# A change to a kernel

A Trainium2 kernel in raw Bass. Each change is traced through the code before it is run; then its result is given, and at the end why.

## The inputs

From the reference program:

~~~python
kernel_name = 'mk_xattn_ffn_d1_seqx_r4_41db5a'
~~~

The reference program's inputs, by name, type and shape:

~~~text
x: float32 [8, 256, 256]
ctx_1024: float32 [8, 120, 256]
mask_SxS2_bk1: bool [256, 120]
mask_BxS2_bf0: bool [8, 120]
L0_xattn_Wq: float32 [256, 256]
L0_xattn_bq: float32 [256]
L0_xattn_Wk: float32 [256, 256]
L0_xattn_bk: float32 [256]
L0_xattn_Wv: float32 [256, 256]
L0_xattn_bv: float32 [256]
L0_xattn_Wo: float32 [256, 256]
L0_xattn_bo: float32 [256]
L0_ffn_router_w: float32 [256, 8]
L0_ffn_router_b: float32 [8]
L0_ffn_expert_w: float32 [8, 256, 256]
L0_ffn_expert_b: float32 [8, 256]
~~~

## The kernel

This version passes the check below. Parts that the changes do not touch are left out, as marked.

~~~python
from contextlib import ExitStack
import concourse.bass as bass
from concourse import mybir
F32 = mybir.dt.float32
F32R = mybir.dt.float32r
BF16 = mybir.dt.bfloat16
U8 = mybir.dt.uint8
U32 = mybir.dt.uint32
I32 = mybir.dt.int32
ALU = mybir.AluOpType
ACT = mybir.ActivationFunctionType
AX_X = mybir.AxisListType.X
P = 128
BIG = float(2 ** 100)
EPS = 1e-5
def xattn_moe_kernel(nc, x, ctx_in, attn_mask, key_mask, Wq, Wk, Wv, Wo, bq_bk, bv, bo,
                     router_w, router_b, expert_w, expert_b, out):
    B, T, D = x.shape
    S = key_mask.shape[0] - 8
    E = router_w.shape[1]
    H = 16
    DK = D // H
    SCALE = 1.0 / float(DK) ** 0.5
    KC = D // P
    TH = T // P
    G = 4
    NQ = H // G
    NP = TH * 2
# ... lines 29 to 48 stand in the diff
            return es.enter_context(nc.sbuf_tensor(name, shape, dt))
        def sem(name):
            return es.enter_context(nc.semaphore(name))
        identf = sb("identf", [P, P])
# ... lines 53 to 58 left out
        mhalf = sb("mhalf", [P, TH])
        w_nat = sb("w_nat", [P, 4, KC, D])
        e_nat = sb("e_nat", [P, E, D])
        eH = sb("eH", [P, KC, E, D], F32R)
        eL = sb("eL", [P, KC, E, D], F32R)
# ... lines 64 to 68 left out
        eb = sb("eb", [E, D])
# ... lines 70 to 73 left out
        xr = sb("xr", [P, NT, CW])
# ... lines 75 to 94 left out
        ou = sb("ou", [P, H // G, T])
        rd = sb("rd", [P, TH, H])
        on = sb("on", [P, TH, D])
# ... lines 98 to 118 stand in the diff
        trin = sb("trin", [P, E, E])
        sbk = sb("sbk", [P, E])
# ... lines 121 to 139 stand in the diff
        lg = sb("lg", [P, TH, E])
        mx8 = sb("mx8", [P, TH, 8])
        ix8 = sb("ix8", [P, TH, 8], U32)
        ixf = sb("ixf", [P, TH])
# ... lines 144 to 151 stand in the diff
        RT = ps[6]
        RTk = RT[:, :].rearrange("p (k t) -> p k t", k=KC)
        TRk = TR[:, :].rearrange("p (k t) -> p k t", k=KC)
        PJk = PJ[:, :].rearrange("p (k t) -> p k t", k=KC)
        OVg = OV[:, :].rearrange("p (g t) -> p g t", g=2)
# ... lines 157 to 182 stand in the diff
            return slice(TH * b, TH * b + TH)
        @block.sync
        def _(sp):
# ... lines 186 to 195 left out
            sp.dma_start(rb_b[:, :], router_b.partition_broadcast(P)).then_inc(s("d_bias"), 16)
            sp.dma_start(eb[:, :], expert_b).then_inc(s("d_bias"), 16)
            sp.dma_start(r_nat[:, :, :], router_w.rearrange("(k p) e -> p k e", p=P)).then_inc(s("d_bias"), 16)
            for b in range(2, B):
# ... lines 200 to 207 stand in the diff
            sp.wait_ge(s("v_eb"), 1)
            sp.dma_start(bias_d.rearrange("n e d -> e n d"), ebs[:, :, :].bitcast(F32)).then_inc(s("d_ebs"), 16)
# ... lines 210 to 233 stand in the diff
            pool.memset(identf[:, :], 0.0).then_inc(c, 1)
# ... lines 235 to 251 left out
            pool.affine_select(out=sel[:, :, :], in_=sel[:, :, :], compare_op=ALU.not_equal, fill=1.0,
                               base=0, pattern=[[-1, M0], [0, S]], channel_multiplier=1).then_inc(c, 1)
            def late_constants():
                n = s("c_late")
                pool.iota(iota8[:, :], pattern=[[1, E]], base=0, channel_multiplier=0,
                          allow_small_or_imprecise_dtypes=True).then_inc(n, 1)
                pool.memset(utri[:, :], 1.0).then_inc(n, 1)
                pool.memset(tri8[:, :, :], 1.0).then_inc(n, 1)
# ... lines 260 to 275 stand in the diff
                                   base=0, pattern=[[1, E], [-1, E]], channel_multiplier=0).then_inc(n, 1)
            def rsqrt1(b):
                pool.wait_ge(s("v_ve1"), b + 1)
                if b >= 1:
                    pool.wait_ge(s("v_xn"), b)
                pool.tensor_tensor(rs1[:, :], ve1[:, :], mhalf[:, :], ALU.pow).then_inc(s("g_r1"), 1)
            def add_bo(b):
                if b == 0:
                    pool.wait_ge(s("d_bias"), 16 * 5)
                pool.wait_ge(s("v_xn"), b + 1)
                pool.tensor_tensor(xr[:, tiles(b), 0:D], xr[:, tiles(b), 0:D], bo_b[:, :].unsqueeze(1).to_broadcast([P, TH, D]),
# ... lines 287 to 300 stand in the diff
                pool.indirect_dma_start(out_rows, bass.IndirectOffsetOnAxis(
                    ap=hb[:, j % HR, C_ID:C_ID + 1].bitcast(U32), axis=0), ob[:, j % HR, :], None,
                    bounds_check=B * T - 1, oob_is_err=False).then_inc(s(f"d_o{j % HR}"), 16)
# ... lines 304 to 306 left out
                pool.tensor_copy(eH[:, k, e0:e0 + 2, :], e_nat[:, e0:e0 + 2, :]).then_inc(s("g_eH"), 1)
# ... lines 308 to 314 left out
            for i in ITER:
                A, C = i + 2, i - 1
                if i == -1:
                    late_constants()
                if A + 1 < B:
                    rsqrt1(A + 1)
# ... lines 321 to 346 stand in the diff
        RTb = RT[:, 0:KC * T // 2].bitcast(BF16).rearrange("p (c t) -> p c t", c=KC)
        @block.tensor
        def _(pe):
            def three(out_ap, l, r):
                n = 0
                for k in range(KC):
                    for a, c in ((l[0], r[0]), (l[0], r[1]), (l[1], r[0])):
                        n += 1
                        t = pe.matmul(out_ap, a(k), c(k), start=(n == 1), stop=(n == 3 * KC))
                return t
            def turn4(bank, src):
                for k in range(KC):
                    for h in range(TH):
                        t = pe.transpose(bank[:, k, h * P:(h + 1) * P], src(h, k), identf[:, :])
                return t
# ... lines 362 to 439 left out
            def c_out_turn(b):
                pe.wait_ge(s("a_ov"), 2 * b + 2)
                for h, bank in enumerate((TR, PJ)):
                    if h == 0:
                        read("v_va", b + 3)
                    else:
                        read("v_x1", b - 1)
                        read("v_qL", b + 2)
                    for g in range(H // G):
                        t = pe.transpose(bank[:, g * P:(g + 1) * P], ou[:, g, h * P:(h + 1) * P], identf[:, :])
                    t.then_inc(s("p_ot"), 1)
            def c_norm_turn(b):
                pe.wait_ge(s("v_on"), TH * (b + 1))
                turn4(TRk, lambda h, k: on[:, h, k * P:(k + 1) * P]).then_inc(s("p_on"), 1)
            def c_project(b):
                pe.wait_ge(s("a_oT"), b + 1)
                if b == 0:
                    pe.wait_ge(s("d_w3"), 16)
                for h in range(TH):
                    t = full(PJk[:, h, :], lambda k: oT[:, k, h * P:(h + 1) * P], lambda k: w_nat[:, 3, k, :])
# ... lines 460 to 477 stand in the diff
            def r_ranks(b):
                pe.wait_ge(s("v_oh"), b + 1)
                if b >= 1:
                    pe.wait_ge(s("v_slot"), b)
# ... lines 482 to 526 stand in the diff
                    if m >= 2:
                        pe.wait_ge(s("v_by"), m - 1)
                    prod = PROD[m % 2].rearrange("p (o d) -> p o d", o=1)
                    pe.matmul(prod, oner[:, :], ebp[:, bass.ds(e, 1), :], start=True, stop=False)
                    for k in range(KC):
                        pe.matmul(prod, bH[:, m % 3, k, :], eH[:, k, bass.ds(e, 1), :], start=False, stop=False)
# ... lines 533 to 557 stand in the diff
            def keep_warm(n):
# ... lines 559 to 569 left out
            for i in ITER:
                A, M, C, R = i + 2, i + 1, i - 1, i - 2
                isA, isM, isS, isC, isR = (0 <= n < B for n in (A, M, i, C, R))
                for f in range(NF):
                    if f == 0:
                        if isS:
                            st(i, 0)
                        if i == -1:
                            mx(M, 0)
                            read("v_va", M)
                            a_keys(A)
# ... lines 581 to 589 stand in the diff
                            mx(M, 0)
                    if f == 3:
# ... lines 592 to 603 stand in the diff
                                pe.wait_ge(s("v_on"), TH * C + 2)
                            read("v_qL", M)
                            a_x_turn(A)
                    if f == 4:
                        if isS:
                            st(i, 1)
                        if i == -1:
# ... lines 611 to 625 stand in the diff
                    if f == 6:
# ... lines 627 to 675 stand in the diff
                    if b or e:
                        act.wait_ge(s("p_pv"), NQ * b + 2 * e - 1 + r // 2)
                    act.activation(pr[:, r, :, :], SC[r][0:S, :], ACT.Exp, scale=SCALE).then_inc(s("a_exp"), 1)
# ... lines 679 to 701 left out
            def gate_exp(b):
                act.wait_ge(s("v_lc"), b + 1)
                act.activation(le[:, :, :], lc[:, :, :], ACT.Exp).then_inc(s("a_le"), 1)
            def norm_high(b):
                act.wait_ge(s("p_on"), b + 1)
                if b >= 1:
                    act.wait_ge(s("p_op"), b)
                act.activation(oT[:, :, :], TR[:, :], ACT.Copy).then_inc(s("a_oT"), 1)
            def hidden_high(b):
                act.wait_ge(s("p_hT"), b + 1)
# ... lines 712 to 734 stand in the diff
                act.activation(kpf[:, :], kp8[:, :], ACT.Copy, scale=-BIG).then_inc(s("a_mk"), 1)
                act.wait_ge(s("a_mk"), 2)
                mask_table(0)
            def mask_table(b):
                act.activation(tT[:, b, :, :], amf[:, :].unsqueeze(1).to_broadcast([P, KC, T]), ACT.Identity,
                               bias=kpf[:, b:b + 1]).then_inc(s("a_tT"), 1)
# ... lines 741 to 770 left out
            for i in ITER:
                A, M, C, R = i + 2, i + 1, i - 1, i - 2
                isA, isM, isS, isC, isR = (0 <= n < B for n in (A, M, i, C, R))
                for f in range(NF):
# ... lines 775 to 788 stand in the diff
                            keys_masked_high(A)
# ... lines 790 to 796 stand in the diff
                        if i == -1:
# ... lines 798 to 803 left out
                    if f == 5:
                        if isR:
                            gate_exp(R)
                        if isC:
                            norm_high(C)
# ... lines 809 to 816 stand in the diff
                            max_copy(M)
# ... lines 818 to 821 left out
                        if A + 1 < B:
# ... lines 823 to 832 stand in the diff
            def link(ins):
                cnt[0] += 1
                ins.then_inc(s("dve"), 1)
                v.wait_ge(s("dve"), cnt[0])
# ... lines 837 to 892 left out
            def route_logits(b):
# ... lines 894 to 903 left out
                link(i)
                link(v.tensor_scalar(ixf[:, :], ix8[:, :, 0], float(E - 1), None, ALU.min))
# ... lines 906 to 936 stand in the diff
                link(v.tensor_tensor(trin[:, :, :], tri8[:, :, :], nblk[:, :].unsqueeze(1).to_broadcast([P, E, E]), ALU.mult))
                link(v.tensor_reduce(sbk[:, :], trin[:, :, :], AX_X, ALU.add))
# ... lines 939 to 953 stand in the diff
                for r in range(NP):
                    v.wait_ge(s("p_mx"), 2 * NP * b + NP * h + r + 1)
# ... lines 956 to 958 left out
            def normalise(b):
# ... lines 960 to 969 left out
            def residual(b):
                v.wait_ge(s("p_op"), b + 1)
                v.wait_ge(s("g_xbo"), b + 1)
                v.tensor_tensor(xr[:, tiles(b), 0:D], xr[:, tiles(b), 0:D], PJk, ALU.add).then_inc(s("v_x1"), 1)
                v.wait_ge(s("v_x1"), b + 1)
                if b >= 1:
                    v.wait_ge(s("g_r2"), b)
# ... lines 977 to 1014 stand in the diff
            ln1_apply(0)
            v.wait_ge(s("d_bqk"), 16)
# ... lines 1017 to 1022 left out
            for i in ITER:
                A, M, C, R = i + 2, i + 1, i - 1, i - 2
                isA, isM, isS, isC, isR = (0 <= n < B for n in (A, M, i, C, R))
                for f in range(NF):
                    if f == 0:
                        if i == -1:
                            maxima(M, 0)
# ... lines 1030 to 1067 stand in the diff
                    if f == 6:
# ... lines 1069 to 1075 stand in the diff
                        if A + 1 < B:
# ... lines 1077 to 1097 stand in the diff
def _layouts(np, inputs):
    i = {n.replace("L0_xattn_", "").replace("L0_ffn_", ""): np.asarray(a) for n, a in inputs.items()}
    D, H = i["Wq"].shape[0], 16
    DK = D // H
# ... lines 1102 to 1104 left out
    B, S = ctx.shape[1:]
# ... lines 1106 to 1132 left out
~~~

## The check

Each version is built for the chip and then run in the instruction-level simulator with its race detector on. The run must end, and the outputs must be finite and agree with the reference within bounds. A version can fail by a data race, a semaphore race, a deadlock, NaN or inf, wrong values, a read of memory that it has not written, or a refusal by the build. The simulator fills memory that was never written with NaN and refuses most reads of bytes that still belong to an earlier tile.

## Change 1, to the kernel above

~~~diff
--- before.py
+++ after.py
@@ -29,20 +29,20 @@
     NF = 8
     NT = B * TH
     M0 = 8
-    SB = B - 2
-    NS = SB * TH
-    NB = NS + E - 1
+    FB = (0, 5, B)
+    NSP = [(FB[p + 1] - FB[p]) * TH for p in range(2)]
+    NBP = [n + E - 1 for n in NSP]
+    NB = sum(NBP)
     EP = E // 2
-    NU = TH * EP
     HR = 8
-    CW = D + 4
-    C_RS, C_NB, C_GATE, C_ID = D, D + 1, D + 2, D + 3
+    CW = 2 * D + 2
+    C_HN, C_GATE, C_ID = D, 2 * D, 2 * D + 1
+    NS = max(NSP)
     CAPR = P + NS * P
     U0 = CAPR // P
-    EARLY = 6
     es = ExitStack()
     bias_d = nc.dram_tensor("expert_bias_parts", [2, E, D], F32).ap()
-    rows_d = nc.dram_tensor("rows_by_expert", [E * CAPR, CW], F32).ap()
+    rows_d = [nc.dram_tensor(f"rows_by_expert_{p}", [E * CAPR, CW], F32).ap() for p in range(2)]
     out_rows = out.rearrange("b t d -> (b t) d")
     with es:
         def sb(name, shape, dt=F32):
@@ -98,21 +98,19 @@
         oT = sb("oT", [P, KC, T])
         st2 = sb("st2", [P, TH, 6])
         mv2 = sb("mv2", [P, TH, 2])
-        rs2 = sb("rs2", [P, TH])
+        rs2 = sb("rs2", [P, NT])
+        nb2 = sb("nb2", [P, NT])
         ve2 = sb("ve2", [P, TH])
-        hn = sb("hn", [P, TH, D])
         hT = sb("hT", [P, KC, T])
-        hH = sb("hH", [P, B - SB, KC, T], F32R)
-        hL = sb("hL", [P, B - SB, KC, T], F32R)
         utri = sb("utri", [P, P], BF16)
         onesb = sb("onesb", [P, P], BF16)
         tri8 = sb("tri8", [P, E, E])
         j128 = sb("j128", [P, E, NS])
-        jblk = sb("jblk", [P, NB])
-        jrow = sb("jrow", [P, NB])
+        jblk = sb("jblk", [P, NBP[0]])
+        jrow = sb("jrow", [P, NBP[0]])
         zer = sb("zer", [P, CW])
         oh = sb("oh", [P, NT, E], BF16)
-        cum = sb("cum", [P, NS + 1, E], BF16)
+        cum = sb("cum", [P, NT + 2, E], BF16)
         tot = sb("tot", [P, E])
         cmpn = sb("cmpn", [P, E, NS])
         nblk = sb("nblk", [P, E])
@@ -121,19 +119,18 @@
         endb = sb("endb", [P, E])
         first = sb("first", [P, E])
         rk = sb("rk", [P, TH, E])
-        slot = sb("slot", [P, NS], U32)
-        done = sb("done", [P, NB, E + 1])
-        mine = sb("mine", [P, NB, E])
-        place = sb("place", [P, NB, E])
-        bef = sb("bef", [P, NB])
+        slot = sb("slot", [P, NT], U32)
+        done = sb("done", [P, NBP[0], E + 1])
+        mine = sb("mine", [P, NBP[0], E])
+        place = sb("place", [P, NBP[0], E])
+        bef = sb("bef", [P, NBP[0]])
         be = sb("be", [P, NB], I32)
         ra = sb("ra", [P, NB], I32)
         hb = sb("hb", [P, HR, CW])
-        hnb = sb("hnb", [P, 2, D])
         ob = e_nat[:, 0:HR, :]
         ebs = sb("ebs", [E, 2, D], F32R)
-        ebp = sb("ebp", [33, E, D], F32R)
-        oner = sb("oner", [33, P], F32R)
+        ebp = sb("ebp", [P, E, D], F32R)
+        oner = sb("oner", [P, P], F32R)
         warm = sb("warm", [P, 512], BF16)
         bH = sb("bH", [P, 3, KC, P], F32R)
         bL = sb("bL", [P, 3, KC, P], F32R)
@@ -144,8 +141,6 @@
         lc = sb("lc", [P, TH, E])
         le = sb("le", [P, TH, E])
         sm = sb("sm", [P, TH])
-        dsp = sb("dsp", [P, 2, TH, E])
-        dT = sb("dT", [E, T])
         ps = [es.enter_context(nc.psum_tensor(f"ps{i}", [P, 512], F32)) for i in range(8)]
         TR, PJ, OV = ps[0], ps[1], ps[7]
         SC = ps[2:6]
@@ -157,26 +152,28 @@
         def tile_row(r):
             return slice(32 * r, 32 * r + 32)
         NCONST = 12
-        NLATE = 13
+        NLATE = 15
         S_ = {}
         def s(name):
             if name not in S_:
                 S_[name] = sem(name)
             return S_[name]
-        for n in ("d_w0 d_w1 d_w2 d_w3 d_e d_bqk d_mk d_bias d_z d_c0 d_c1 d_out d_sc d_ebs d_ebp "
-                  "c_pool c_late c_warm c_dve p_dn v_dn a_T a_dT g_eH g_e a_mk a_kbH a_kbL "
-                  "g_r1 g_r2 p_xT p_q p_k p_v p_st p_pv p_mx p_T p_ot p_on p_op p_hT p_lg p_dT p_bs "
-                  "a_tT a_xT a_qH a_kH a_exp a_oT a_hT a_hH a_hn a_le "
-                  "v_ve1 v_xn v_qL v_kL v_va v_mx v_on v_x1 v_ve2 v_nb v_hL v_lc v_oh v_dsp v_acc "
-                  "a_ov g_xbo p_rk v_slot v_be a_eb v_eb a_hb p_bT a_bH v_bL p_by v_by "
+        for n in ("d_w0 d_w1 d_w2 d_w3 d_e d_bqk d_mk d_bias d_z0 d_z1 d_c0 d_c1 d_sc d_ebs d_ebp "
+                  "c_pool c_late c_warm c_dve a_T g_eH g_e a_mk a_kbH a_kbL "
+                  "g_r1 g_r2 p_xT p_q p_k p_v p_st p_pv p_mx p_T p_ot p_on p_op p_hT p_lg "
+                  "a_tT a_xT a_qH a_kH a_exp a_oT a_hT a_hn a_le "
+                  "v_ve1 v_xn v_qL v_kL v_va v_mx v_on v_x1 v_ve2 v_nb v_lc v_oh "
+                  "a_ov g_xbo p_rk v_slot v_be a_eb v_eb p_bT a_bH v_bL p_by v_by "
                   "dve").split() + [f"d_x{b}" for b in range(B)] + [f"d_hb{i}" for i in range(HR)] + [f"d_o{i}" for i in range(HR)]:
             s(n)
         block = es.enter_context(nc.Block())
-        ITER = range(-1, B + 2)
-        UB = [(OV, PJ)[n % 2] for n in range(NU)] + [(OV, PJ, TR)[n % 3] for n in range(NU)]
-        def unit(u):
-            b, n = SB + u // NU, u % NU
-            return b, n // TH, n % TH, UB[u]
+        ITER = range(-1, B)
+        def phase(b):
+            return int(b >= FB[1])
+        def phase_of_block(j):
+            return int(j >= NBP[0])
+        def place_in_cum(t):
+            return t + phase(t // TH)
         TURN = [SC[0][:, 0:D], SC[1][:, 0:D]]
         PROD = [SC[2][:, 0:D], SC[3][:, 0:D]]
         def tiles(b):
@@ -200,8 +197,8 @@
                 load(b)
             sp.dma_start(e_nat[:, :, :], expert_w.rearrange("e (k p) d -> k p e d", p=P)[0]).then_inc(s("d_e"), 16)
             sp.wait_ge(s("c_dve"), 2)
-            sp.dma_start(rows_d.rearrange("(e r) d -> r e d", e=E)[0:P],
-                         zer[:, :].unsqueeze(1).to_broadcast([P, E, CW])).then_inc(s("d_z"), 16)
+            zeros = zer[:, :].unsqueeze(1).to_broadcast([P, E, CW])
+            sp.dma_start(rows_d[0].rearrange("(e r) d -> r e d", e=E)[0:P], zeros).then_inc(s("d_z0"), 16)
             sp.wait_ge(s("g_e"), EP)
             sp.dma_start(e_nat[:, :, :], expert_w.rearrange("e (k p) d -> k p e d", p=P)[1]).then_inc(s("d_e"), 16)
             sp.wait_ge(s("a_eb"), 1)
@@ -210,24 +207,23 @@
             sp.wait_ge(s("d_ebs"), 16)
             sp.wait_ge(s("c_late"), NLATE)
             for n in range(2):
-                sp.dma_start(ebp[32 * n:32 * n + 1, :, :].bitcast(F32), bias_d[n:n + 1]).then_inc(s("d_ebp"), 16)
+                sp.dma_start(ebp[n:n + 1, :, :].bitcast(F32), bias_d[n:n + 1]).then_inc(s("d_ebp"), 16)
+            sp.dma_start(rows_d[1].rearrange("(e r) d -> r e d", e=E)[0:P], zeros).then_inc(s("d_z1"), 16)
             def load_block(j):
+                p = int(j >= NBP[0])
                 if j >= HR:
                     sp.wait_ge(s(f"d_o{j % HR}"), 16 * (j // HR))
                 row = sp.value_load(ra[0:1, j:j + 1], min_val=0, max_val=E * CAPR - P)
-                sp.dma_start(hb[:, j % HR, :], rows_d[bass.ds(row, P), :]).then_inc(s(f"d_hb{j % HR}"), 16)
+                sp.dma_start(hb[:, j % HR, :], rows_d[p][bass.ds(row, P), :]).then_inc(s(f"d_hb{j % HR}"), 16)
             sp.wait_ge(s("g_e"), KC * EP)
-            sp.wait_ge(s("v_be"), 2)
-            sp.wait_ge(s("d_z"), 16)
-            sp.wait_ge(s("d_sc"), 16 * NS)
-            for j in range(NB):
-                load_block(j)
-            for t in range(NS, NT):
-                sp.wait_ge(s("v_dn"), (t // TH - SB) * NU + (EP - 1) * TH + t % TH + 1)
-                sp.dma_start(out[t // TH, (t % TH) * P:(t % TH + 1) * P, :], xr[:, t, 0:D]).then_inc(s("d_out"), 16)
+            for p in range(2):
+                sp.wait_ge(s("v_be"), 2 * p + 1)
+                sp.wait_ge(s(f"d_z{p}"), 16)
+                sp.wait_ge(s("d_sc"), 16 * TH * FB[p + 1])
+                for j in range(NBP[p]):
+                    load_block(NBP[0] * p + j)
             for i in range(HR):
                 sp.wait_ge(s(f"d_o{i}"), 16 * len([j for j in range(NB) if j % HR == i]))
-            sp.wait_ge(s("d_out"), 16 * (NT - NS))
         @block.gpsimd
         def _(pool):
             c = s("c_pool")
@@ -260,16 +256,18 @@
                 pool.memset(onesb[:, :], 1.0).then_inc(n, 1)
                 pool.iota(j128[:, :, :], pattern=[[CAPR, E], [P, NS]], base=P, channel_multiplier=0,
                           allow_small_or_imprecise_dtypes=True).then_inc(n, 1)
-                pool.iota(jrow[:, :], pattern=[[P, NB]], base=0, channel_multiplier=0,
+                pool.iota(jrow[:, :], pattern=[[P, NBP[0]]], base=0, channel_multiplier=0,
                           allow_small_or_imprecise_dtypes=True).then_inc(n, 1)
-                pool.iota(jblk[:, :], pattern=[[1, NB]], base=0, channel_multiplier=0,
+                pool.iota(jblk[:, :], pattern=[[1, NBP[0]]], base=0, channel_multiplier=0,
                           allow_small_or_imprecise_dtypes=True).then_inc(n, 1)
-                pool.iota(cum[:, 0, :], pattern=[[U0, E]], base=1, channel_multiplier=0,
-                          allow_small_or_imprecise_dtypes=True).then_inc(n, 1)
+                for p in range(2):
+                    pool.iota(cum[:, TH * FB[p] + p, :], pattern=[[U0, E]], base=1, channel_multiplier=0,
+                              allow_small_or_imprecise_dtypes=True).then_inc(n, 1)
                 pool.iota(xr[:, :, C_ID].bitcast(I32), pattern=[[P, NT]], base=0, channel_multiplier=1).then_inc(n, 1)
-                pool.memset(oner[:, :].bitcast(F32), 1.0).then_inc(n, 1)
+                pool.memset(oner[:, :].bitcast(F32), 0.0).then_inc(n, 1)
                 pool.memset(ebp[:, :, :].bitcast(F32), 0.0).then_inc(n, 1)
-                pool.wait_ge(n, NLATE - 2)
+                pool.wait_ge(n, NLATE - 3)
+                pool.memset(oner[0:2, :].bitcast(F32), 1.0).then_inc(n, 1)
                 pool.affine_select(out=utri[:, :], in_=utri[:, :], compare_op=ALU.is_gt, fill=0.0,
                                    base=0, pattern=[[1, P]], channel_multiplier=-1).then_inc(n, 1)
                 pool.affine_select(out=tri8[:, :, :], in_=tri8[:, :, :], compare_op=ALU.is_gt, fill=0.0,
@@ -287,14 +285,15 @@
                                    ALU.add).then_inc(s("g_xbo"), 1)
             def rsqrt2(b):
                 pool.wait_ge(s("v_ve2"), b + 1)
-                pool.tensor_tensor(xr[:, tiles(b), C_RS], ve2[:, :], mhalf[:, :], ALU.pow).then_inc(s("g_r2"), 1)
+                pool.tensor_tensor(rs2[:, tiles(b)], ve2[:, :], mhalf[:, :], ALU.pow).then_inc(s("g_r2"), 1)
             def scatter(b):
-                if b == 0:
-                    pool.wait_ge(s("d_z"), 16)
+                p = phase(b)
+                if b == FB[p]:
+                    pool.wait_ge(s(f"d_z{p}"), 16)
                     pool.wait_ge(s("c_late"), NLATE)
                 pool.wait_ge(s("v_slot"), b + 1)
                 for t in range(TH * b, TH * b + TH):
-                    pool.indirect_dma_start(rows_d, bass.IndirectOffsetOnAxis(ap=slot[:, t:t + 1], axis=0),
+                    pool.indirect_dma_start(rows_d[p], bass.IndirectOffsetOnAxis(ap=slot[:, t:t + 1], axis=0),
                                             xr[:, t, :], None).then_inc(s("d_sc"), 16)
             def store_block(j):
                 pool.wait_ge(s("v_by"), j + 1)
@@ -321,26 +320,21 @@
                     add_bo(A + 1)
                 for n in {-1: [0, 1], 0: [2, 3], 1: [4], 2: [5], 3: [6], 4: [7]}.get(i, []):
                     split_experts(n)
-                if i == B:
-                    for j in range(EARLY):
-                        store_block(j)
-                if 0 <= i - 2 < SB:
+                if 0 <= i - 2:
                     scatter(i - 2)
                 if 0 <= C < B:
                     rsqrt2(C)
-            for j in range(EARLY, NB):
+            store_block(0)
+            store_block(1)
+            rsqrt2(B - 1)
+            for j in range(2, 6):
                 store_block(j)
-        STEPS = {B: [[], [0], [1], [2], [3, 4], [5], [6, 7], [8]],
-                 B + 1: [[9, 10], [11], [12], [13], [14, 15], [16], [17, 18], [19, 20]]}
-        DENSE = {B: [[], [], [], [], [], [], [], [0]],
-                 B + 1: [[], [1], [2], [3], [4], [5], [6], [7]]}
-        SUMS = {B + 1: [[0], [], [1], [2], [3], [4], [5], [6]]}
-        LOADS = {B: [[], [0, 1], [2], [3, 4], [5], [6], [7, 8], [9, 10]],
-                 B + 1: [[11], [12, 13], [14], [15, 16], [17], [18], [], []]}
-        def at(table, i, f):
-            return table[i][f] if i in table else []
-        def left(table, n):
-            return range(max(sum(table[B + 1], [])) + 1, n)
+            scatter(B - 2)
+            for j in range(6, 9):
+                store_block(j)
+            scatter(B - 1)
+            for j in range(9, NB):
+                store_block(j)
         RT_LG = RT[:, 256:256 + TH * E].rearrange("p (h e) -> p h e", h=TH)
         RT_RK = RT[:, 272:272 + TH * E].rearrange("p (h e) -> p h e", h=TH)
         RT_TOT = RT[:, 288:288 + E]
@@ -460,18 +454,16 @@
                 t.then_inc(s("p_op"), 1)
             def c_hidden_turn(b):
                 pe.wait_ge(s("a_hn"), b + 1)
-                turn4(TRk, lambda h, k: hn[:, h, k * P:(k + 1) * P]).then_inc(s("p_hT"), 1)
+                turn4(TRk, lambda h, k: xr[:, TH * b + h, C_HN + k * P:C_HN + (k + 1) * P]).then_inc(s("p_hT"), 1)
             def c_logits(b):
                 pe.wait_ge(s("a_hT"), b + 1)
                 if b == 0:
                     pe.wait_ge(s("d_bias"), 16 * 5)
                 if b >= 1:
                     pe.wait_ge(s("v_lc"), b)
-                    pe.wait_ge(s("v_slot"), min(b, SB))
-                if b == SB:
+                    pe.wait_ge(s("v_slot"), b)
+                if b == FB[1]:
                     pe.wait_ge(s("v_be"), 2)
-                if b > SB:
-                    pe.wait_ge(s("v_acc"), b - SB)
                 for h in range(TH):
                     t = full(RT_LG[:, h, :], lambda k: hT[:, k, h * P:(h + 1) * P], lambda k: r_nat[:, k, :])
                 t.then_inc(s("p_lg"), 1)
@@ -482,45 +474,31 @@
                 for h in range(TH):
                     t = TH * b + h
                     pe.matmul(RT_RK[:, h, :], utri[:, :], oh[:, t, :], start=True, stop=False)
-                    m = pe.matmul(RT_RK[:, h, :], onesb[:, :], cum[:, t, :], start=False, stop=True)
-                if b == SB - 1:
-                    m = pe.matmul(RT_TOT, onesb[:, :], cum[:, NS, :], start=True, stop=True)
+                    m = pe.matmul(RT_RK[:, h, :], onesb[:, :], cum[:, place_in_cum(t), :], start=False, stop=True)
+                if b + 1 in FB:
+                    m = pe.matmul(RT_TOT, onesb[:, :], cum[:, place_in_cum(t) + 1, :], start=True, stop=True)
                 m.then_inc(s("p_rk"), 1)
-            def r_gates_turn(b):
-                pe.wait_ge(s("v_dsp"), b - SB + 1)
-                if b > SB:
-                    pe.wait_ge(s("v_acc"), b - SB)
-                for h in range(TH):
-                    t = pe.transpose(RT[0:E, h * P:(h + 1) * P], dsp[:, b % 2, h, :], identf[:, :])
-                t.then_inc(s("p_dT"), 1)
-            def r_bias(b):
-                pe.wait_ge(s("a_dT"), b - SB + 1)
-                for h in range(TH):
-                    t = pe.matmul(RTk[:, h, :], dT[:, h * P:(h + 1) * P], eb[:, :], start=True, stop=True)
-                t.then_inc(s("p_bs"), 1)
             experts = {}
-            def load_experts(js):
-                for j in js:
-                    if j == 0:
-                        pe.wait_ge(s("v_be"), 1)
-                    if j < NB:
-                        experts[j] = pe.value_load(be[0:1, j:j + 1], min_val=0, max_val=E - 1)
             def block_step(j):
                 if j < NB:
-                    pe.wait_ge(s("a_hb"), j + 1)
+                    if j in (0, NBP[0]):
+                        pe.wait_ge(s("v_be"), 2 * phase_of_block(j) + 2)
+                    experts[j] = pe.value_load(be[0:1, j:j + 1], min_val=0, max_val=E - 1)
+                    pe.wait_ge(s(f"d_hb{j % HR}"), 16 * (j // HR + 1))
                     if j == 0:
                         pe.wait_ge(s("v_mx"), 2 * NP * B)
+                        pe.wait_ge(s("a_exp"), 2 * NP * B)
                     if j >= 2:
                         pe.wait_ge(s("v_bL"), j - 1)
                     for k in range(KC):
-                        t = pe.transpose(TURN[j % 2][:, k * P:(k + 1) * P], hnb[:, j % 2, k * P:(k + 1) * P], identf[:, :])
+                        t = pe.transpose(TURN[j % 2][:, k * P:(k + 1) * P],
+                                         hb[:, j % HR, C_HN + k * P:C_HN + (k + 1) * P], identf[:, :])
                     t.then_inc(s("p_bT"), 1)
                 if j >= 2:
                     m = j - 2
                     e = experts.pop(m)
                     pe.wait_ge(s("v_bL"), m + 1)
                     if m == 0:
-                        pe.wait_ge(s("a_exp"), 2 * NQ * B)
                         pe.wait_ge(s("d_ebp"), 32)
                         pe.wait_ge(s("c_late"), NLATE)
                         pe.wait_ge(s("g_e"), KC * EP)
@@ -533,25 +511,6 @@
                         pe.matmul(prod, bH[:, m % 3, k, :], eL[:, k, bass.ds(e, 1), :], start=False, stop=False)
                         t = pe.matmul(prod, bL[:, m % 3, k, :], eH[:, k, bass.ds(e, 1), :], start=False, stop=(k == KC - 1))
                     t.then_inc(s("p_by"), 1)
-            def dense_unit(u):
-                b, p, h, bank = unit(u)
-                if u == 0:
-                    pe.wait_ge(s("g_e"), KC * EP)
-                if u % NU == 0:
-                    pe.wait_ge(s("v_hL"), b - SB + 1)
-                if u == 0:
-                    pe.wait_ge(s("a_ov"), 2 * B)
-                if bank is PJ:
-                    pe.wait_ge(s("v_x1"), B)
-                if bank is TR:
-                    pe.wait_ge(s("v_hL"), B - SB)
-                before = [w for w in range(u) if UB[w] is bank]
-                if before:
-                    pe.wait_ge(s("v_dn"), before[-1] + 1)
-                hi, lo = hH[:, b - SB, :, :], hL[:, b - SB, :, :]
-                three(bank[:, :].rearrange("p (e d) -> p e d", e=2),
-                      (lambda k: hi[:, k, h * P:(h + 1) * P], lambda k: lo[:, k, h * P:(h + 1) * P]),
-                      (lambda k: eH[:, k, 2 * p:2 * p + 2, :], lambda k: eL[:, k, 2 * p:2 * p + 2, :])).then_inc(s("p_dn"), 1)
             def read(name, b, per=1):
                 if 0 <= b < B:
                     pe.wait_ge(s(name), per * (b + 1))
@@ -581,9 +540,7 @@
                     if f == 1:
                         if isA and i >= 0:
                             a_values(A)
-                        if R == SB - 1:
-                            c_hidden_turn(R)
-                        elif isC:
+                        if isC:
                             c_out_turn(C)
                     if f == 2:
                         if isM and i >= 0:
@@ -592,12 +549,8 @@
                         if isS:
                             pv(i, 0)
                             pv(i, 1)
-                        if R == SB - 1:
-                            c_logits(R)
-                            c_out_turn(C)
-                        elif isR:
-                            if isC:
-                                pe.wait_ge(s("v_on"), TH * C + 1)
+                        if isR:
+                            pe.wait_ge(s("v_on"), TH * C + 1)
                             c_hidden_turn(R)
                         if isA:
                             if isC:
@@ -611,15 +564,11 @@
                             mx(M, 1)
                             a_values(A)
                     if f == 5:
-                        if R == SB - 1:
-                            r_ranks(R)
                         if isC:
                             if isR:
                                 pe.wait_ge(s("a_hT"), R + 1)
-                                if R >= SB:
-                                    pe.wait_ge(s("v_hL"), R - SB + 1)
                             c_norm_turn(C)
-                        if isR and R != SB - 1:
+                        if isR:
                             c_logits(R)
                         if isA:
                             a_queries(A)
@@ -627,49 +576,50 @@
                         if isM and i >= 0:
                             mx(M, 1)
                     if f == 7:
-                        if isR and R < SB - 1:
+                        if isR:
                             r_ranks(R)
-                        if isR and R >= SB:
-                            r_gates_turn(R)
                         if isS:
                             pv(i, 2)
                             pv(i, 3)
                         if isC:
                             read("v_qL", A)
                             c_project(C)
-                        if isR and R >= SB:
-                            r_bias(R)
                         if isM:
-                            if R < SB:
-                                read("v_slot", R)
+                            read("v_slot", R)
                             turn_max(M)
                         if A + 1 < B:
                             read("v_va", A)
                             a_keys(A + 1)
-                    for u in at(DENSE, i, f):
-                        dense_unit(u)
-                    load_experts(at(LOADS, i, f))
-                    for j in at(STEPS, i, f):
-                        block_step(j)
-            for j in left(STEPS, NB + 2):
+            c_out_turn(B - 1)
+            block_step(0)
+            block_step(1)
+            c_norm_turn(B - 1)
+            block_step(2)
+            c_project(B - 1)
+            block_step(3)
+            c_hidden_turn(B - 2)
+            block_step(4)
+            c_logits(B - 2)
+            block_step(5)
+            block_step(6)
+            pe.wait_ge(s("a_hT"), B - 1)
+            c_hidden_turn(B - 1)
+            r_ranks(B - 2)
+            block_step(7)
+            c_logits(B - 1)
+            block_step(8)
+            block_step(9)
+            block_step(10)
+            r_ranks(B - 1)
+            for j in range(11, NB + 2):
                 block_step(j)
-            for u in left(DENSE, 2 * NU):
-                dense_unit(u)
         @block.scalar
         def _(act):
-            def block_part(j):
-                if j < NB:
-                    act.wait_ge(s(f"d_hb{j % HR}"), 16 * (j // HR + 1))
-                    if j >= 2:
-                        act.wait_ge(s("p_bT"), j - 1)
-                    act.activation(hnb[:, j % 2, :], hb[:, j % HR, 0:D], ACT.Identity, scale=hb[:, j % HR, C_RS:C_RS + 1],
-                                   bias=hb[:, j % HR, C_NB:C_NB + 1]).then_inc(s("a_hb"), 1)
-                if 1 <= j <= NB:
-                    m = j - 1
-                    act.wait_ge(s("p_bT"), m + 1)
-                    if m >= 3:
-                        act.wait_ge(s("p_by"), m - 2)
-                    act.activation(bH[:, m % 3, :, :], TURN[m % 2], ACT.Copy).then_inc(s("a_bH"), 1)
+            def block_high(m):
+                act.wait_ge(s("p_bT"), m + 1)
+                if m >= 3:
+                    act.wait_ge(s("p_by"), m - 2)
+                act.activation(bH[:, m % 3, :, :], TURN[m % 2], ACT.Copy).then_inc(s("a_bH"), 1)
             def exp(b, e):
                 for r in range(NP):
                     act.wait_ge(s("p_st"), 2 * NP * b + NP * e + r + 1)
@@ -712,23 +662,16 @@
                 if b >= 1:
                     act.wait_ge(s("p_lg"), b)
                 act.activation(hT[:, :, :], TR[:, :], ACT.Copy).then_inc(s("a_hT"), 1)
-                if b >= SB:
-                    act.activation(hH[:, b - SB, :, :], TR[:, :], ACT.Copy).then_inc(s("a_hH"), 1)
             def max_copy(b):
                 act.wait_ge(s("p_T"), b + 1)
                 act.activation(tT[0:M0, b, :, :], RTb[0:M0], ACT.Copy).then_inc(s("a_T"), 1)
             def hidden(b):
                 act.wait_ge(s("v_nb"), b + 1)
-                if b >= 1:
-                    act.wait_ge(s("p_hT"), b)
                 for h in range(TH):
                     t = TH * b + h
-                    a = act.activation(hn[:, h, :], xr[:, t, 0:D], ACT.Identity, scale=xr[:, t, C_RS:C_RS + 1],
-                                       bias=xr[:, t, C_NB:C_NB + 1])
+                    a = act.activation(xr[:, t, C_HN:C_HN + D], xr[:, t, 0:D], ACT.Identity, scale=rs2[:, t:t + 1],
+                                       bias=nb2[:, t:t + 1])
                 a.then_inc(s("a_hn"), 1)
-            def gates_copy(b):
-                act.wait_ge(s("p_dT"), b - SB + 1)
-                act.activation(dT[:, :], RT[0:E, 0:T], ACT.Copy).then_inc(s("a_dT"), 1)
             def masks():
                 act.wait_ge(s("d_mk"), 32)
                 act.activation(amf[:, :], am8[:, :], ACT.Copy, scale=-BIG).then_inc(s("a_mk"), 1)
@@ -775,14 +718,10 @@
                     if f == 0:
                         if i == -1:
                             keys_high(A)
-                        if R == SB - 1:
-                            hidden(R)
                         if isS:
                             exp(i, 0)
                     if f == 1:
-                        if R == SB - 1:
-                            hidden_high(R)
-                        elif isR:
+                        if isR:
                             hidden(R)
                     if f == 2:
                         if isA and i >= 0:
@@ -790,7 +729,7 @@
                     if f == 3:
                         if isS:
                             out_copy(i, 0)
-                        if isR and R != SB - 1:
+                        if isR:
                             hidden_high(R)
                         if isA:
                             x_high(A)
@@ -809,8 +748,6 @@
                         if isA:
                             queries_high(A)
                     if f == 7:
-                        if isR and R >= SB:
-                            gates_copy(R)
                         if isS:
                             out_copy(i, 1)
                         if i == -1:
@@ -823,10 +760,24 @@
                             keys_high(A + 1)
                         if i == 0:
                             split_expert_bias()
-                    for j in at(STEPS, i, f):
-                        block_part(j)
-            for j in left(STEPS, NB + 3):
-                block_part(j)
+            block_high(0)
+            block_high(1)
+            norm_high(B - 1)
+            hidden(B - 2)
+            block_high(2)
+            block_high(3)
+            hidden_high(B - 2)
+            block_high(4)
+            hidden(B - 1)
+            block_high(5)
+            gate_exp(B - 2)
+            block_high(6)
+            hidden_high(B - 1)
+            block_high(7)
+            block_high(8)
+            gate_exp(B - 1)
+            for j in range(9, NB):
+                block_high(j)
         @block.vector
         def _(v):
             cnt = [0]
@@ -906,31 +857,24 @@
             def route_choice(b):
                 for h in range(TH):
                     i = v.tensor_scalar(oh[:, TH * b + h, :], iota8[:, :], ixf[:, h:h + 1], None, ALU.is_equal)
-                if b < SB:
-                    link(i)
-                    for h in range(TH):
-                        t = TH * b + h
-                        i = v.tensor_tensor(cum[:, t + 1, :], cum[:, t, :], oh[:, t, :], ALU.add)
-                        if h == 0:
-                            link(i)
+                link(i)
+                for h in range(TH):
+                    t = TH * b + h
+                    c = place_in_cum(t)
+                    i = v.tensor_tensor(cum[:, c + 1, :], cum[:, c, :], oh[:, t, :], ALU.add)
+                    if h == 0:
+                        link(i)
                 i.then_inc(s("v_oh"), 1)
                 v.wait_ge(s("a_le"), b + 1)
                 link(v.tensor_reduce(sm[:, :], le[:, :, :], AX_X, ALU.add))
-                i = v.reciprocal(xr[:, tiles(b), C_GATE], sm[:, :])
-                if b >= SB:
-                    link(i)
-                    for h in range(TH):
-                        i = v.tensor_scalar(dsp[:, b % 2, h, :], oh[:, TH * b + h, :],
-                                            xr[:, TH * b + h, C_GATE:C_GATE + 1], None, ALU.mult)
-                    i.then_inc(s("v_dsp"), 1)
+                v.reciprocal(xr[:, tiles(b), C_GATE], sm[:, :])
             def slots(b):
                 v.wait_ge(s("p_rk"), b + 1)
                 link(v.tensor_tensor(rk[:, :, :], RT_RK, oh[:, tiles(b), :], ALU.mult))
                 v.tensor_reduce(slot[:, tiles(b)], rk[:, :, :], AX_X, ALU.max).then_inc(s("v_slot"), 1)
-            def add_bias(b):
-                v.wait_ge(s("p_bs"), b - SB + 1)
-                v.tensor_tensor(xr[:, tiles(b), 0:D], xr[:, tiles(b), 0:D], RTk, ALU.add).then_inc(s("v_acc"), 1)
-            def blocks():
+            def blocks(p):
+                n, j0 = NBP[p], NBP[0] * p
+                dn, mn, pl = done[:, 0:n, :], mine[:, 0:n, :], place[:, 0:n, :]
                 link(v.tensor_copy(tot[:, :], RT_TOT))
                 link(v.tensor_tensor(cmpn[:, :, :], tot[:, :].unsqueeze(2).to_broadcast([P, E, NS]), j128[:, :, :], ALU.is_gt))
                 link(v.tensor_reduce(nblk[:, :], cmpn[:, :, :], AX_X, ALU.add))
@@ -939,15 +883,15 @@
                 link(v.tensor_tensor(endb[:, :], sbk[:, :], nblk[:, :], ALU.add))
                 v.scalar_tensor_tensor(out=first[:, :], in0=endb[:, :], scalar=-float(P), in1=tot[:, :],
                                        op0=ALU.mult, op1=ALU.add)
-                link(v.tensor_tensor(done[:, :, 1:E + 1], endb[:, :].unsqueeze(1).to_broadcast([P, NB, E]),
-                                     jblk[:, :].unsqueeze(2).to_broadcast([P, NB, E]), ALU.is_le))
-                v.tensor_tensor(mine[:, :, :], done[:, :, 0:E], done[:, :, 1:E + 1], ALU.subtract)
-                link(v.tensor_tensor(place[:, :, :], first[:, :].unsqueeze(1).to_broadcast([P, NB, E]),
-                                     jrow[:, :].unsqueeze(2).to_broadcast([P, NB, E]), ALU.add))
-                link(v.tensor_tensor(place[:, :, :], place[:, :, :], mine[:, :, :], ALU.mult))
-                v.tensor_reduce(ra[:, :], place[:, :, :], AX_X, ALU.max).then_inc(s("v_be"), 1)
-                link(v.tensor_reduce(bef[:, :], done[:, :, 1:E + 1], AX_X, ALU.add))
-                v.tensor_scalar(be[:, :], bef[:, :], float(E - 1), None, ALU.min).then_inc(s("v_be"), 1)
+                link(v.tensor_tensor(dn[:, :, 1:E + 1], endb[:, :].unsqueeze(1).to_broadcast([P, n, E]),
+                                     jblk[:, 0:n].unsqueeze(2).to_broadcast([P, n, E]), ALU.is_le))
+                v.tensor_tensor(mn, dn[:, :, 0:E], dn[:, :, 1:E + 1], ALU.subtract)
+                link(v.tensor_tensor(pl, first[:, :].unsqueeze(1).to_broadcast([P, n, E]),
+                                     jrow[:, 0:n].unsqueeze(2).to_broadcast([P, n, E]), ALU.add))
+                link(v.tensor_tensor(pl, pl, mn, ALU.mult))
+                v.tensor_reduce(ra[:, j0:j0 + n], pl, AX_X, ALU.max).then_inc(s("v_be"), 1)
+                link(v.tensor_reduce(bef[:, 0:n], dn[:, :, 1:E + 1], AX_X, ALU.add))
+                v.tensor_scalar(be[:, j0:j0 + n], bef[:, 0:n], float(E - 1), None, ALU.min).then_inc(s("v_be"), 1)
             def maxima(b, h):
                 if h == 0 and b >= 2:
                     v.wait_ge(s("p_T"), b - 1)
@@ -977,38 +921,25 @@
                 ln_stats(lambda h: xr[:, TH * b + h, 0:D], st2, mv2, ve2, "v_ve2")
             def hidden_offset(b):
                 v.wait_ge(s("g_r2"), b + 1)
-                v.scalar_tensor_tensor(out=xr[:, tiles(b), C_NB], in0=mv2[:, :, 0], scalar=-1.0,
-                                       in1=xr[:, tiles(b), C_RS], op0=ALU.mult, op1=ALU.mult).then_inc(s("v_nb"), 1)
-            def hidden_low(b):
-                v.wait_ge(s("a_hH"), b - SB + 1)
-                v.tensor_tensor(hL[:, b - SB, :, :], TRk, hH[:, b - SB, :, :].bitcast(F32), ALU.subtract).then_inc(s("v_hL"), 1)
-            def block_part(j):
-                if 1 <= j <= NB:
-                    m = j - 1
-                    v.wait_ge(s("a_bH"), m + 1)
-                    if m >= 3:
-                        v.wait_ge(s("p_by"), m - 2)
-                    v.tensor_tensor(bL[:, m % 3, :, :], TURN[m % 2].rearrange("p (k t) -> p k t", k=KC),
-                                    bH[:, m % 3, :, :].bitcast(F32), ALU.subtract).then_inc(s("v_bL"), 1)
-                if j >= 3:
-                    m = j - 3
-                    v.wait_ge(s("p_by"), m + 1)
-                    if m >= HR:
-                        v.wait_ge(s(f"d_o{m % HR}"), 16 * (m // HR))
-                    v.scalar_tensor_tensor(out=ob[:, m % HR, :], in0=PROD[m % 2], scalar=hb[:, m % HR, C_GATE:C_GATE + 1],
-                                           in1=hb[:, m % HR, 0:D], op0=ALU.mult, op1=ALU.add).then_inc(s("v_by"), 1)
-            def dense_part(u):
-                b, p, h, bank = unit(u)
-                v.wait_ge(s("v_dsp"), b - SB + 1)
-                v.wait_ge(s("p_dn"), u + 1)
-                for e in range(2):
-                    i = v.scalar_tensor_tensor(out=xr[:, TH * b + h, 0:D], in0=bank[:, e * D:(e + 1) * D],
-                                               scalar=dsp[:, b % 2, h, 2 * p + e:2 * p + e + 1],
-                                               in1=xr[:, TH * b + h, 0:D], op0=ALU.mult, op1=ALU.add)
-                    if e == 0:
-                        link(i)
-                i.then_inc(s("v_dn"), 1)
-                v.wait_ge(s("v_dn"), u + 1)
+                v.scalar_tensor_tensor(out=nb2[:, tiles(b)], in0=mv2[:, :, 0], scalar=-1.0, in1=rs2[:, tiles(b)],
+                                       op0=ALU.mult, op1=ALU.mult).then_inc(s("v_nb"), 1)
+            def block_low(m):
+                v.wait_ge(s("a_bH"), m + 1)
+                if m >= 3:
+                    v.wait_ge(s("p_by"), m - 2)
+                v.tensor_tensor(bL[:, m % 3, :, :], TURN[m % 2].rearrange("p (k t) -> p k t", k=KC),
+                                bH[:, m % 3, :, :].bitcast(F32), ALU.subtract).then_inc(s("v_bL"), 1)
+            def block_out(m):
+                v.wait_ge(s("p_by"), m + 1)
+                if m >= HR:
+                    v.wait_ge(s(f"d_o{m % HR}"), 16 * (m // HR))
+                v.scalar_tensor_tensor(out=ob[:, m % HR, :], in0=PROD[m % 2], scalar=hb[:, m % HR, C_GATE:C_GATE + 1],
+                                       in1=hb[:, m % HR, 0:D], op0=ALU.mult, op1=ALU.add).then_inc(s("v_by"), 1)
+            def block_step(j):
+                if j < NB:
+                    block_low(j)
+                if j >= 2:
+                    block_out(j - 2)
             ln1_stats(0)
             v.wait_ge(s("c_pool"), NCONST)
             v.tensor_reduce(ind[:, :], ind8[:, :].rearrange("p (r e) -> p e r", e=2), AX_X, ALU.add).then_inc(s("c_dve"), 1)
@@ -1030,38 +961,30 @@
                             keys_low(A)
                         if isR:
                             hidden_offset(R)
+                        if i == B - 1:
+                            blocks(0)
                     if f == 1:
                         if isA and i >= 0:
                             values(A)
-                        if isC and R != SB - 1:
+                        if isC:
                             normalise(C)
                     if f == 2:
                         if isM and i >= 0:
                             maxima(M, 0)
-                    if f == 3:
-                        if R == SB - 1:
-                            route_logits(R)
-                            normalise(C)
-                            route_choice(R)
                     if f == 4:
                         if i == -1:
                             maxima(M, 1)
                             values(A)
-                        if isR and R >= SB:
-                            hidden_low(R)
                         if A + 1 < B:
                             ln1_stats(A + 1)
                     if f == 5:
-                        if R == SB - 1:
-                            slots(R)
-                            blocks()
-                        elif isR:
+                        if isR:
                             if R == 0:
                                 v.wait_ge(s("c_late"), NLATE)
                             route_logits(R)
                         if A + 1 < B:
                             ln1_apply(A + 1)
-                        if isR and R != SB - 1:
+                        if isR:
                             route_choice(R)
                         if isA:
                             queries_low(A)
@@ -1069,7 +992,7 @@
                         if isM and i >= 0:
                             maxima(M, 1)
                     if f == 7:
-                        if isR and R < SB - 1:
+                        if isR:
                             slots(R)
                         if isC:
                             residual(C)
@@ -1077,21 +1000,34 @@
                             keys_low(A + 1)
                         if isM:
                             empty_rows(M)
-                        if isR and R >= SB:
-                            add_bias(R)
-                            v.wait_ge(s("v_acc"), R - SB + 1)
                         if i == 0:
                             v.wait_ge(s("a_eb"), 1)
                             v.tensor_tensor(ebs[:, 1, :], eb[:, :], ebs[:, 0, :].bitcast(F32),
                                             ALU.subtract).then_inc(s("v_eb"), 1)
-                    for u in at(SUMS, i, f):
-                        dense_part(u)
-                    for j in at(STEPS, i, f):
-                        block_part(j)
-            for j in left(STEPS, NB + 3):
-                block_part(j)
-            for u in left(SUMS, 2 * NU):
-                dense_part(u)
+            hidden_offset(B - 2)
+            normalise(B - 1)
+            block_step(0)
+            block_step(1)
+            block_step(2)
+            residual(B - 1)
+            block_step(3)
+            block_step(4)
+            hidden_offset(B - 1)
+            route_logits(B - 2)
+            block_step(5)
+            route_choice(B - 2)
+            block_step(6)
+            slots(B - 2)
+            block_step(7)
+            route_logits(B - 1)
+            block_step(8)
+            route_choice(B - 1)
+            block_step(9)
+            block_step(10)
+            slots(B - 1)
+            blocks(1)
+            for j in range(11, NB + 2):
+                block_step(j)
 _OUTS = [((8, 256, 256), 'float32')]
 def _tiles(a):
     return a.reshape(a.shape[0] // P, P, -1).transpose(1, 0, 2)
~~~

### Trace

1. Hunks in order.
- Sizes: `FB=(0,5,8)`. With B=8, TH=2, E=8, D=256 this gives NSP=[10,6], NBP=[17,13], NB=30, NS=10, CAPR=1408, U0=11, CW=514. `rows_d` becomes two DRAM tensors.
- Buffers: `rs2`, `nb2`, `cum`, `slot`, `be`, `ra`, `xr`, `zer`, `hb`, `ebp`, `oner` are resized. `hn`, `hH`, `hL`, `hnb`, `dsp`, `dT` go.
- Semaphores: `d_z` splits into `d_z0` and `d_z1`. `d_sc` stays single. The dense and `a_hb` semaphores go.
- SP: two phases of zeroing and loading.
- Pool: late constants, `rsqrt2` target, scatter per phase, new tail.
- PE, ACT, DVE: dense path removed, `ITER` ends at i=7, tails unrolled. `blocks(0)` runs at i=7, f=0, and `blocks(1)` runs in the tail.

2. Late constants. Increments before the wait: iota8, utri, tri8, onesb, j128, jrow, jblk, two cum, C_ID, oner, ebp, which is 12 = `NLATE - 3`. Then come the oner rows and two selects: 15. The count agrees. `oner` is one only on partitions 0-1, and `ebp` is zero outside rows 0-1, so the K=128 bias product is the same sum.

3. Are the rank indices right? Seeds sit at `cum` 0 and 11. `place_in_cum` maps t=0 to 0, t=9 to 9, t=10 to 11 and t=15 to 16. Totals are at 10 and 17, inside 18. Seed sum over partitions: 128*(1+11e) = 128+1408e, the base of expert e after its zero rows. The largest bf16 value, 78+10, is exact. Phase 0 holds at most 1280 ranks, and CAPR-128 = 1280. Block counts 10+7=17 and 6+7=13 match NBP. Indices hold. The writers of `zer` and of `done` column 0 are among the omitted lines.

4. Is the hidden row complete before the scatter? `hidden(b)` writes `xr[..., C_HN:]` and raises `a_hn`. PE then raises `p_hT`, ACT `a_hT`, PE `p_lg`, DVE `v_oh`, PE `p_rk`, DVE `v_slot`. `pool.wait_ge(s("v_slot"), b + 1)` closes it. `rs2` and `nb2` come through `g_r2` and `v_nb`.

5. Tail deadlock?
- Pool stores 0 and 1 need `v_by` 2, raised in DVE step 3, before `hidden_offset(7)` asks `g_r2` 8.
- PE steps 0..3 need `v_bL` up to 2, and ACT has `block_high(0..1)` before `norm_high(7)`.
- `c_hidden_turn(6)` needs `a_hn` 7: ACT `hidden(6)` needs `v_nb` 7, the first DVE tail call.
- Middle: `r_ranks(6)` needs `v_oh` 7, after DVE step 5, whose product is PE step 5, already issued.
- PE step 10 needs `v_bL` 9 and `v_by` 7, both from DVE step 8.
- DVE step 10 writes ob slot 0 after `d_o0` 16, from store 0.
- `scatter(7)` follows store 8 (`v_by` 9, DVE step 10), and `slots(7)` follows that step too.
- SP phase 1 waits `v_be` 3 from `blocks(1)`. PE block 17 waits `v_be` 4.
No cycle appears.

6. TR, PJ, SC in the tail. `c_out_turn(7)` writes TR after `c_project(6)` waited `a_oT` 7, and PJ after `v_x1` 7. `c_norm_turn(7)` waits `v_on` 16. `c_hidden_turn(6)` follows `a_oT` 8. `c_hidden_turn(7)` follows `a_hT` 7. TURN and PROD open after `v_mx` 64 and `a_exp` 64. Rotation is held by `v_bL` j-1 and `v_by` m-1.

7. RT bank: who else touches it while `blocks(0)` reads RT_TOT? RT holds the max transpose in columns 0:256, logits at 256, ranks at 272 and totals at 288. `r_ranks(4)` at i=6, f=7 writes RT_TOT, since b+1=5 is in FB. DVE reads it only at i=7, f=0: `link(v.tensor_copy(tot[:, :], RT_TOT))`. In between, PE at i=6, f=7 has M=7 and so executes `read("v_slot", R)`, a wait for 5, then `turn_max(7)`, writing RT. `v_slot` 5 is raised by `slots(4)`, before `blocks(0)`; it protects the rank read, not the total read. The PE waits that cover that read, such as `pe.wait_ge(s("v_be"), 2)` in `c_logits(5)` at i=7, f=5, come after `turn_max(7)`.

8. Does the other direction order it, with DVE waiting for `p_T` 8 before `blocks(0)`? After `slots(4)` DVE runs `residual(5)`, `empty_rows(7)`, `hidden_offset(5)`, `blocks(0)`. `hidden_offset(5)` waits `g_r2` 6, which Pool raises from `v_ve2` alone. The printed `p_T` wait is in `maxima` for h=0, and asks only b-1; `maxima(7,0)` asked 6. The bodies of `turn_max` and `empty_rows` are left out. No printed line orders the pair. ACT `max_copy(7)` also reads RT after `p_T` 8, unordered with the DVE read.

9. Does this matter with disjoint columns? The Trainium skill's PSUM page says any two engines on one bank and quadrant at once collide, even at disjoint columns and even for two reads. The transpose result that `max_copy` reads, `RTb[0:M0]`, is in quadrant 0, and `tot` reads all 128 partitions. The before version had `r_ranks(5)` and `blocks()` at i=7, f=5, where M=8 is out of range and no max transpose followed, so this overlap is new.

10. `d_sc`. SP waits `16 * TH * FB[1]` = 160 for phase 0. `scatter(5)`, in phase 1, raises the same semaphore and waits only `d_z1`, `c_late` and `v_slot` 6. Nothing makes it wait for SP's check or for scatter 4 to land. The Trainium skill's DMA page warns that a shared semaphore's count can be filled by a later DMA's early engines. So 160 can be met while rows of `scatter(4)` are still in flight, and `rows_d[0]` is read unordered. Before, the only wait was for the full total. `v_slot` 6 comes from `slots(5)` at i=7, f=7, so the overlap is less tight in time, but it is open.

11. Space. Growth is about 25.3 KiB of new bytes against 13.1 KiB removed, net near 12 KiB per partition. The total cannot be formed from the printed lines.

12. Weighing. Values, indices and tail order hold. Two orderings are missing. The earlier one is the RT bank: `turn_max(7)` by PE (and `max_copy(7)` by ACT) against the DVE read of RT_TOT in `blocks(0)`, at the border of i=6 and i=7. The later one is the partial wait on `d_sc`, which could be reported as a semaphore race or as a DRAM race. The forecast is a data race through the PSUM bank, with the semaphore race as the next candidate.

Verdict before the run: it fails with a data race (chance of passing: 27 in 100).

### Result

The version failed with a data race.

~~~text
PsumBankConflict: PSUM bank conflict (core 0): DVE READ(ps6) and the earlier PE WRITE(ps6) both use PSUM bank 6, partitions 0-31, and nothing orders them: the earlier instruction is PE instruction #1013 and engine DVE is only synchronized with PE instructions through #1009.
Prior Instruction I-2211 :  PE Matmult out=[dt.bfloat16@ps6_set+384:[[1024, 8], [1, 128]]] in=[dt.bfloat16@identb_set:[[128, 128], [1, 128]], dt.bfloat16@nm_set+56:[[64, 128], [1, 8]]] start_tensor_calc=True stop_tensor_calc=True is_transpose=True tile_size=(128, 32) tile_position=(0, 0)  update:S[p_T]++1
Current Instruction I-4846 : DVE TensorCopy out=[dt.float32@tot_set:[[8, 128], [1, 8]]] in=[dt.float32@ps6_set+288:[[512, 128], [1, 8]]]  update:S[dve]++1
~~~

## Trying a fix

Steps 7 and 9 found it: PE #1013 is a transpose of `turn_max(7)`, the DVE TensorCopy is `tot` reading `ps6_set+288` in `blocks(0)`, and DVE knows PE only through #1009. A PE wait before `turn_max(7)` also orders `max_copy(7)`. Step 10's shared `d_sc` needs one semaphore per phase.

~~~diff
--- before.py
+++ after.py
@@ -159,5 +159,5 @@
                 S_[name] = sem(name)
             return S_[name]
-        for n in ("d_w0 d_w1 d_w2 d_w3 d_e d_bqk d_mk d_bias d_z0 d_z1 d_c0 d_c1 d_sc d_ebs d_ebp "
+        for n in ("d_w0 d_w1 d_w2 d_w3 d_e d_bqk d_mk d_bias d_z0 d_z1 d_c0 d_c1 d_sc0 d_sc1 d_ebs d_ebp "
                   "c_pool c_late c_warm c_dve a_T g_eH g_e a_mk a_kbH a_kbL "
                   "g_r1 g_r2 p_xT p_q p_k p_v p_st p_pv p_mx p_T p_ot p_on p_op p_hT p_lg "
@@ -220,5 +220,5 @@
                 sp.wait_ge(s("v_be"), 2 * p + 1)
                 sp.wait_ge(s(f"d_z{p}"), 16)
-                sp.wait_ge(s("d_sc"), 16 * TH * FB[p + 1])
+                sp.wait_ge(s(f"d_sc{p}"), 16 * NSP[p])
                 for j in range(NBP[p]):
                     load_block(NBP[0] * p + j)
@@ -295,5 +295,5 @@
                 for t in range(TH * b, TH * b + TH):
                     pool.indirect_dma_start(rows_d[p], bass.IndirectOffsetOnAxis(ap=slot[:, t:t + 1], axis=0),
-                                            xr[:, t, :], None).then_inc(s("d_sc"), 16)
+                                            xr[:, t, :], None).then_inc(s(f"d_sc{p}"), 16)
             def store_block(j):
                 pool.wait_ge(s("v_by"), j + 1)
@@ -587,4 +587,6 @@
                         if isM:
                             read("v_slot", R)
+                            if R == FB[1] - 1:
+                                pe.wait_ge(s("v_be"), 1)
                             turn_max(M)
                         if A + 1 < B:
~~~

`v_be` 1 follows the linked copy of `tot`, so the last max transpose and its later reader come after that read. DVE reached the read without PE #1013, so the new wait should close no cycle. `d_sc0` and `d_sc1` end at 160 and 96, each waited for in full. One semaphore is added after many were removed. The remaining risk is a fault in the unrolled tail that the early stop hid, such as an unordered slot or bank. Chance of passing: 77 in 100.

The patched version passed the check.

The run confirms that the four hunks together pass; the patched version was not run on a chip. The bank wait cures the reported fault. It asks for more than the read of `RT_TOT`: `v_be` 1 comes only with the write of `ra`, so PE also waits for most of `blocks(0)`. Calling `blocks(0)` right after `slots(4)`, with the same PE wait, is another possible mend; it was not run. The `d_sc` split answers step 10. No run tested it alone, so its need rests on the code: the increments of `scatter(5)` are ordered neither after SP's wait for 160 nor after the increments that this wait is meant to count.

## Why change 1 failed

The deciding rule is on the Trainium skill's PSUM page: two engines may not use one bank and 32-partition quadrant at once, even in disjoint columns.

In the kernel before the change, `blocks()` came at i=7, f=5, right after `slots(5)` had waited `p_rk` 6, which PE raises after the last max transpose.

The result on hardware could be wrong: the page reports a 1004 status and wrong data in colliding reads, so `tot` could be wrong.

The trace in hindsight. Steps 7 and 9 decided it. Step 1 lists `nb2` among the resized buffers, but the diff adds it as a new one. Step 11 is off: "about 25.3 KiB" recounts to about 25.1 KiB (`xr` 16256, `hb` 8128, `zer` 1016, small buffers about 300 bytes); its net of near 12 KiB holds.

Step 8 leaned on the left-out bodies of `turn_max` and `empty_rows`; the run settles that nothing there orders the pair. The space doubt is settled too, since the simulator ran.

Step 10's second fault, `d_sc` 160 being met by `scatter(5)`, stands in the code of the failing version and never showed as a failure of its own. The patched version lacks it, as each phase's wait is for that semaphore's full total.

To carry over. When an access to a PSUM bank is moved within a pipelined loop, list the other engines' accesses to the same bank and 32-partition quadrant around the new place, other columns included, and find what orders each against the moved one. When a semaphore's full-total wait becomes a partial one, check whether later DMAs on it can fill the count.
